# A change to a kernel

A Trainium2 kernel in raw Bass. Each change is traced through the code before it is run; then its result is given, and at the end why.

## The inputs

From the reference program:

~~~python
kernel_name = 'mk_decoder_preln_d1_seqx_r2_84d666'
~~~

The reference program's inputs, by name, type and shape:

~~~text
x: float32 [16, 100, 512]
ctx_1024: float32 [16, 722, 512]
L0_attn_WQ: float32 [512, 2048]
L0_attn_bQ: float32 [2048]
L0_attn_WK: float32 [512, 512]
L0_attn_bK: float32 [512]
L0_attn_WV: float32 [512, 2048]
L0_attn_bV: float32 [2048]
L0_attn_WO: float32 [512, 512]
L0_attn_bO: float32 [512]
L0_attn_sink_scalars: float32 [64]
L0_attn_v_nulls: float32 [64, 32]
L0_xattn_Wq: float32 [512, 512]
L0_xattn_bq: float32 [512]
L0_xattn_Wk: float32 [512, 512]
L0_xattn_bk: float32 [512]
L0_xattn_Wv: float32 [512, 512]
L0_xattn_bv: float32 [512]
L0_xattn_Wo: float32 [512, 512]
L0_xattn_bo: float32 [512]
L0_ffn_w_freq_real: float32 [512, 512]
L0_ffn_w_freq_imag: float32 [512, 512]
L0_ffn_bias: float32 [512]
~~~

## The kernel

This version passes the check below. Parts that the changes do not touch are left out, as marked.

~~~python
from contextlib import ExitStack
import numpy as np
import concourse.bass as bass
import concourse.mybir as mybir
F32 = mybir.dt.float32
F32R = mybir.dt.float32r
ALU = mybir.AluOpType
ACT = mybir.ActivationFunctionType
AX = mybir.AxisListType
B, T, D, KV = 16, 100, 512, 722
DH, NH, NBR = 32, 16, 4
CC = D // 128
# ... lines 13 to 21 left out
class At:
    def __init__(self, const, reg=None, factor=1):
        self.const, self.reg, self.factor = const, reg, factor
    def next(self, n=1):
        return At(self.const + n, self.reg, self.factor)
    def count(self, per, k):
        n = self.const * per + k
        return n if self.reg is None else self.reg * (self.factor * per) + n
def need(eng, sem, value):
    if not isinstance(value, int) or value > 0:
        eng.wait_ge(sem, value)
# ... lines 33 to 36 left out
        self.eng, self.sem, self.n = eng, sem, 0
# ... lines 38 to 48 left out
def split3(pe, out, ah, al, bh, bl, start, stop):
    pe.matmul(out, ah, bh, start=start, stop=False)
    pe.matmul(out, ah, bl, start=False, stop=False)
    return pe.matmul(out, al, bh, start=False, stop=stop)
# ... lines 53 to 57 left out
EVEN, BETWEEN, ODD = slice(0, D // 2 + 1), slice(1, D // 2), slice(D // 2 + 1, D)
class Early:
    def __init__(self, nc, A, ctx):
        self.signs_in, self.w_in = (ctx.enter_context(nc.semaphore(n)) for n in ("early_signs_in", "early_w_in"))
        self.fold_in = [ctx.enter_context(nc.semaphore(f"early_fold_in{c}")) for c in range(CC)]
        with ExitStack() as below:
            sb = lambda n, s: below.enter_context(nc.sbuf_tensor("early_" + n, s, F32))
# ... lines 65 to 68 left out
    def load(self, sp):
        A = self.A
        sp.dma_start(self.signs[:, :, :, :], A["fold_signs"]).then_inc(self.signs_in, 16)
        for c in range(CC):
            rows = slice(128 * c, 128 * c + 128)
# ... lines 74 to 79 left out
def self_program(nc, A, early, x1_dram, y3_dram):
# ... lines 81 to 89 left out
    with ExitStack() as ctx:
        sb = lambda n, s, d=F32: ctx.enter_context(nc.sbuf_tensor("sa_" + n, s, d))
        ps = lambda n, s: ctx.enter_context(nc.psum_tensor("sa_" + n, s, F32))
        sem = lambda n: ctx.enter_context(nc.semaphore("sa_" + n))
# ... lines 94 to 112 left out
        V = sb("V", [T + 1, NL, D])
# ... lines 114 to 132 left out
        s_mm, e_ready, masked = sem("s_mm"), sem("e_ready"), sem("masked")
# ... lines 134 to 136 left out
        piece = lambda n: slice(D * n, D * n + D)
        UNITS = [(A["WQ"] if n < NL else A["WK"], piece(n if n < NL else 0), WqkH, WqkL, c, piece(n))
# ... lines 139 to 169 left out
        block = ctx.enter_context(nc.Block())
# ... lines 171 to 183 left out
        def _(sp):
# ... lines 185 to 191 left out
            def body(b, cur, prev, nxt, far):
                if far:
                    need(sp, xn_ready, b.count(1, 2))
# ... lines 195 to 198 left out
                if prev:
                    if b.const == 1:
                        sp.wait_ge(null_values, NL)
                    need(sp, x1_ready, b.count(1, -1))
# ... lines 203 to 214 left out
        def _(pool):
# ... lines 216 to 221 left out
            def v_low(u):
                _, _, high, low, c, to = UNITS[u]
                pool.wait_ge(hi_made, u + 1)
                pool.tensor_tensor(low[:, c, to], stage[u % RING], high[:, c, to].bitcast(F32),
                                   ALU.subtract).then_inc(v_lo_made, 1)
            def nulls():
                pool.wait_ge(setup_in, 16 * len(SETUP))
                pool.drain()
                for n in range(NL):
                    pool.tensor_tensor(V[0:1, n, :], V[0:1, n, :], null_bias[n], ALU.subtract).then_inc(null_values, 1)
# ... lines 232 to 237 left out
            def body(b, cur, prev, nxt, far):
                bn = b.next()
# ... lines 240 to 283 left out
                if far:
                    pool.wait_ge(var_ready, b.next(2).count(1, 1))
# ... lines 286 to 289 left out
        def _(act):
            def highs(units):
                for u in units:
                    _, _, high, _, c, to = UNITS[u]
                    act.wait_ge(staged[u % RING], 16 * (u // RING + 1))
                    act.activation(high[:, c, to], stage[u % RING], ACT.Copy).then_inc(hi_made, 1)
            def null_exps():
# ... lines 297 to 305 left out
                for br in range(NL):
                    w = exp0[:, NH * br:NH * br + NH].unsqueeze(2).broadcast_to((1, NH, T))
                    last = act.activation(E[0:1, :, br, :], w, ACT.Copy)
                last.then_inc(null_weights, 1)
            def body(b, cur, prev, nxt, far):
                bn = b.next()
                def value(br):
                    act.wait_ge(v_mm, b.count(NL, br + 1))
                    act.activation(V[0:T, br, :], pp[0:T, v_bank(br), :], ACT.Copy).then_inc(v_ready, 1)
                if cur:
                    need(act, num_mm, b.count(HK, 0))
# ... lines 317 to 320 left out
                if prev:
                    need(act, y_mm, b.count(1, -1))
                    for n in range(NL):
                        act.wait_ge(rb_mm, b.count(HK * NL, HK * (n + 1 - NL)))
                        act.activation(rb[:, n, :], rb_bank[n], ACT.Copy).then_inc(rb_ready, 1)
                if nxt and not cur:
                    highs(range(CC))
                for g in range(QC // 4):
                    if cur and g == 1:
                        value(2)
                    if cur:
                        act.wait_ge(hT_mm, b.count(QC // 4, g + 1))
                        act.activation(qkTh[:, 4 * g:4 * g + 4, :], heads(pp[:, hT_bank(g), 0:4 * T], 4),
                                       ACT.Copy).then_inc(hT_hi, 1)
                    if nxt and g == 1:
                        act.wait_ge(xT_mm, bn.count(1, 1))
                        act.activation(xTh[:, :, :], heads(pt[:, 0:CC * T], CC), ACT.Copy).then_inc(xT_hi, 1)
                if nxt and not cur:
                    highs(range(CC, 3 * CC))
                for g in range(QB + 1):
                    if nxt and not cur and 0 < g < QB:
                        highs(range((g + 1) * CC + CC, (g + 2) * CC + CC))
                    if cur and g < NH // 4:
                        for h in range(4 * g, 4 * g + 4):
                            act.wait_ge(s_mm, b.count(NH, h + 1))
                            act.activation(E[0:T, h, :, :], heads(pq[0:T, h % 4, 0:NL * T], NL), ACT.Exp).then_inc(e_ready, 1)
                    if nxt and g:
                        n = g - 1
                        if n == 0:
                            need(act, hT_mm, bn.count(QC // 4, 0))
# ... lines 351 to 356 left out
        def _(dve):
            order = Order(dve, dve_order)
            then = lambda ins: order.after(order.mark(ins))
            def lows(units):
                for u in units:
                    _, _, high, low, c, to = UNITS[u]
                    dve.wait_ge(hi_made, u + 1)
                    dve.tensor_tensor(low[:, c, to], stage[u % RING], high[:, c, to].bitcast(F32),
                                      ALU.subtract).then_inc(lo_made, 1)
# ... lines 366 to 384 left out
            def body(b, cur, prev, nxt, far):
                bn = b.next()
                def rope(n):
# ... lines 388 to 397 left out
                    order.mark(dve.tensor_tensor(first, first, ta, ALU.subtract))
# ... lines 399 to 404 left out
                def normalised(n):
                    need(dve, xT_mm, n)
                    dve.wait_ge(rstd_ready, n + 1)
                    dve.tensor_scalar(xn[:, :], xin[:, :], mv[:, 0:1], rstd[:, :],
                                      ALU.subtract, ALU.mult).then_inc(xn_ready, 1)
                def low(g):
                    dve.wait_ge(hT_hi, b.count(QC // 4, g + 1))
                    dve.tensor_tensor(qkTl[:, 4 * g:4 * g + 4, :], heads(pp[:, hT_bank(g), 0:4 * T], 4),
                                      qkTh[:, 4 * g:4 * g + 4, :].bitcast(F32), ALU.subtract).then_inc(hT_lo, 1)
# ... lines 414 to 425 left out
                def turned():
# ... lines 427 to 429 left out
                    dve.tensor_tensor(xTl[:, :, :], xT[:, :, :], xTh[:, :, :].bitcast(F32), ALU.subtract).then_inc(xT_lo, 1)
# ... lines 431 to 481 left out
                if prev:
                    need(dve, x1_out, b.count(16, -16))
# ... lines 484 to 524 left out
        def _(pe):
            pe.wait_ge(ident_in, 16)
            def value(br):
                for c in range(CC):
                    if br < SV:
                        last = split3(pe, pp[0:T, v_bank(br), :], xTh[:, c, :], xTl[:, c, :],
# ... lines 531 to 535 left out
            def body(b, cur, prev, nxt, far):
                bn = b.next()
# ... lines 538 to 549 left out
                if prev:
# ... lines 551 to 554 left out
                    for n in range(NL):
                        for g in range(CC):
                            for k in range(HK):
                                rows = slice(DH * k, DH * k + DH)
# ... lines 559 to 569 left out
                if nxt:
                    pe.wait_ge(xn_ready, bn.count(1, 1))
                    need(pe, rb_ready, b.count(NL, 0))
# ... lines 573 to 592 left out
                for n in range(QB):
                    if cur:
                        for h in range(4 * n, 4 * n + 4):
                            if h < 4:
                                need(pe, num_used, b.count(NL, 0))
                            else:
                                pe.wait_ge(e_ready, b.count(NH, h - 3))
                            rows, g = slice(DH * (h % 4), DH * (h % 4) + DH), h // 4
                            q = lambda t: t[rows, g:NL * 4:4, :]
                            k = lambda t: t[rows, NL * 4 + g, :]
                            split3(pe, heads(pq[0:T, h % 4, 0:NL * T], NL), k(qkTh), k(qkTl), q(qkTh), q(qkTl),
                                   True, True).then_inc(s_mm, 1)
                    if nxt:
# ... lines 606 to 611 left out
                        cols = slice(D * n, D * n + D)
                        for c in range(CC):
                            last = split3(pe, pp[0:T, qk_bank(n), :], xTh[:, c, :], xTl[:, c, :],
# ... lines 615 to 654 left out
class Tile:
    REST = 4 * T - 3 * 128
    def __init__(self, i):
        self.i = i
        self.rest = i == 12
        self.g, self.t = divmod(i, 3)
        self.rows = 4 * self.REST if self.rest else 128
        self.dims = 128 if self.rest else 2 * DH
    def blocks(self):
        if self.rest:
            return [(DH * g, slice(self.REST * g, self.REST * (g + 1)), 3 * DH, g, slice(T - self.REST, T))
                    for g in range(4)]
        out = []
        for n in range(2):
            h = self.t + n
            lo, hi = max(128 * self.t, T * h), min(128 * self.t + 128, T * h + T)
            out.append((DH * n, slice(lo - 128 * self.t, hi - 128 * self.t), DH * h, self.g, slice(lo - T * h, hi - T * h)))
        return out
def cross_program(nc, A, early, x1_dram, y3_dram, out_dram):
    NT = 13
    STEPS = [[Tile(i) for i in range(NT)][2 * s:2 * s + 2] for s in range(7)]
# ... lines 676 to 678 left out
    HALVES = [(0, HALF), (HALF, KV - HALF)]
    KEY0 = [128 * k for k in range(KC - 1)] + [KV - 128]
# ... lines 681 to 690 left out
    with ExitStack() as ctx:
        sb = lambda n, s, d=F32: ctx.enter_context(nc.sbuf_tensor("ca_" + n, s, d))
        ps = lambda n, s: ctx.enter_context(nc.psum_tensor("ca_" + n, s, F32))
        sem = lambda n: ctx.enter_context(nc.semaphore("ca_" + n))
        chunks = lambda t, n: t.rearrange("p (c d) -> p c d", c=n)
        KH, K32, KL, V = [None, None], [None, None], [None, None], [None, None]
        def own(p):
            KH[p] = sb(f"KH{p}", [128, CC, KV], F32R)
            with ExitStack() as below:
                K32[p] = below.enter_context(nc.sbuf_tensor(f"ca_K32{p}", [128, CC, KV], F32))
            KL[p] = sb(f"KL{p}", [128, CC, KV], F32R)
            V[p] = sb(f"V{p}", [128, KC, D])
        with ExitStack() as below:
            cH0, cL0 = (below.enter_context(nc.sbuf_tensor(f"ca_{n}", [128, CC, HALF], F32R)) for n in ("cH0", "cL0"))
        own(1)
        S = [sb(f"S{r}", [128, KV]) for r in range(SLOTS)]
        W = [sb(f"W{r}", [128, KV]) for r in range(RING)]
        own(0)
        M = sb("M", [128, CC, D])
        folded, spread = early.fold["pp"], early.fold["mp"]
        WkH, WkL, WvH, WvL = (sb(n, [128, CC, D], F32R) for n in ("WkH", "WkL", "WvH", "WvL"))
        WqT, WoT = sb("WqT", [128, CC, D]), sb("WoT", [128, CC, D])
        ident = sb("ident", [128, 128])
        tail_keys = sb("tail_keys", [128, 1])
# ... lines 715 to 725 stand in the diff
        NR = sb("NR", [128, 2, T])
        ctxT = sb("ctxT", [128, CC, T])
        xin, x2 = (sb(n, [T, D]) for n in ("xin", "x2"))
        total, squares, away, rstd, center = (sb(n, [T, 1]) for n in ("total", "squares", "away", "rstd", "center"))
        xT, qT = sb("xT", [128, CC, T]), sb("qT", [128, CC, T])
        with ExitStack() as below:
            acc = below.enter_context(nc.psum_tensor("ca_acc", [128, 2 * CC, 512], F32))
        pS, pT = ps("pS", [128, 1024]), ps("pT", [128, 1024])
        pO, pF, pX = ps("pO", [128, 512]), ps("pF", [128, 2, 512]), ps("pX", [128, 512])
        scores = pS[:, SPLIT:SPLIT + KV]
        NUM, DEN = 0, 2 * T
        GROUPS = 5
        PARTS = 2 * (NT - 1) + 1
        setup_in, w_hi, w_lo = sem("setup_in"), sem("w_hi"), sem("w_lo")
        fold_made, spread_mm, spread_ready, M_mm, M_ready = (
            sem(n) for n in ("fold_made", "spread_mm", "spread_ready", "M_mm", "M_ready"))
        zeroed, bias_mm, bias_ready = sem("zeroed"), sem("bias_mm"), sem("bias_ready")
        dve_order, pool_order, act_order = sem("dve_order"), sem("pool_order"), sem("act_order")
        ctx_in, x_in, x2_free = [sem(f"ctx_in{n}") for n in range(2)], sem("x_in"), sem("x2_free")
        x1_whole = sem("x1_whole")
        ctx_hi, ctx_lo = sem("ctx_hi"), sem("ctx_lo")
        kv_mm, kv_out, k_hi, k_lo = sem("kv_mm"), sem("kv_out"), sem("k_hi"), sem("k_lo")
        total1_ready, mean1_ready, squares1_ready, rstd1_ready, xn1_ready, x1T_mm, x1T_ready = (
            sem(n) for n in ("total1_ready", "mean1_ready", "squares1_ready", "rstd1_ready", "xn1_ready", "x1T_mm",
                             "x1T_ready"))
        mean2_ready, squares2_ready, rstd2_ready, xn2_ready, x2T_mm, x2T_ready = (
# ... lines 752 to 757 stand in the diff
        pt_mm, pt_ready, o_mm, o_kept, ot_ready = (
            sem(n) for n in ("pt_mm", "pt_ready", "o_mm", "o_kept", "ot_ready"))
        y_mm, x2_ready, x2f_ready, f_mm, out_ready = (
            sem(n) for n in ("y_mm", "x2_ready", "x2f_ready", "f_mm", "out_ready"))
        SETUP = [(ident[:, :], A["ident"]), (tail_keys[:, :], A["tail_keys"]),
                 (bq[:, :], A["xbq"]), (bk[:, :], A["xbk"]), (bv[:, :], A["xbv"]),
                 (WqT[:, :, :], A["WqT"].rearrange("(c p) o -> p c o", p=128)),
                 (WoT[:, :, :], A["WoT"].rearrange("(c p) o -> p c o", p=128)),
                 (bias_o[:, :], A["xbo"][0:1, :].broadcast_to((T, D))),
                 (bias_f[:, :], A["ffn_bias"][0:1, :].broadcast_to((T, D)))]
        WSPLIT = [(WkH, WkL, c) for c in range(CC)] + [(WvH, WvL, c) for c in range(CC)]
# ... lines 769 to 772 left out
        def slot_before(b, t):
            i = b.const * NT + t.i - 1
            while slot(At(i // NT), TILES[i % NT]) != slot(b, t):
                i -= 1
            return At(i // NT), i % NT
        def before(b, t, n):
            if t.i >= n:
                return b, t.i - n
            return b.next(-1), ({0: 10, 1: 11, 2: 12, 3: 9}[t.i] if n == 4 else NT - n + t.i)
# ... lines 782 to 791 left out
        def tiles_at(s, b, par, tiles, prev, nxt):
            nb, np_ = b.next(1), 1 - par
            pb = b.next(-1)
            cur = [(b, par, t) for t in STEPS[s]] if tiles else []
            if s:
                last = [(b, par, t) for t in STEPS[s - 1]] if tiles else []
            else:
                last = [(pb, 1 - par, t) for t in STEPS[6]] if prev else []
            if s < 6:
                coming = [(b, par, t) for t in STEPS[s + 1]] if tiles else []
            else:
                coming = [(nb, np_, t) for t in STEPS[0]] if nxt else []
            if s > 1:
                old = [(b, par, t) for t in STEPS[s - 2]] if tiles else []
            else:
                old = [(pb, 1 - par, t) for t in STEPS[5 + s]] if prev else []
            if s > 2:
                older = [(b, par, t) for t in STEPS[s - 3]] if tiles else []
            else:
                older = [(pb, 1 - par, t) for t in STEPS[4 + s]] if prev else []
# ... lines 812 to 814 left out
        def group_of(t):
            if t.rest:
                return GROUPS - 1
            return t.g if t.t == 2 else None
        def slices(s, part, b, par, tiles, nxt):
            if s == 0:
                return [(b, par, n) for n in plan_of(b)[s][part]] if tiles else []
            return [(b.next(), 1 - par, n) for n in plan_of(b.next())[s][part]] if nxt else []
        def plan_of(b):
            return PLAN if b.const else FIRST_PLAN
        def slice_of(b, n):
            return (SLICES if b.const else FIRST_SLICES)[n]
        def context_of(b, half):
            return (cH, cL) if b.const or half == 0 else (cH0, cL0)
        block = ctx.enter_context(nc.Block())
        @block.sync
        def _(sp):
            def load_context(b, half):
                k0, kn = HALVES[half]
                i = b.const + 1 if b.reg is None else b.reg * b.factor + (b.const + 1)
                for piece in range(2):
                    need(sp, ctx_hi, b.next().count(4, 2 * half + piece - 1))
# ... lines 837 to 842 stand in the diff
                    for t, a in SETUP:
                        sp.dma_start(t, a).then_inc(setup_in, 16)
                    sp.wait_ge(x1_whole, 16 * B)
                if nxt:
                    need(sp, x1T_mm, b.count(1, 1))
# ... lines 848 to 853 stand in the diff
                    sp.wait_ge(x2_free, b.count(16, 0))
# ... lines 855 to 860 stand in the diff
            sp.wait_ge(x2_free, 16 * B + 16)
        @block.gpsimd
        def _(pool):
# ... lines 864 to 871 stand in the diff
            order.finish()
            def key_low(bn, pn, n):
                half, _, g = slice_of(bn, n)
                k0, kn = HALVES[half]
                i = 4 * half + g
                pool.wait_ge(k_hi, bn.count(8, i + 1))
                pool.tensor_tensor(KL[pn][:, g, k0:k0 + kn], K32[pn][:, g, k0:k0 + kn],
                                   KH[pn][:, g, k0:k0 + kn].bitcast(F32), ALU.subtract).then_inc(k_lo, 1)
            def context_low(bn, piece):
                kn, cs = HALVES[piece // 2][1], slice(2 * (piece % 2), 2 * (piece % 2) + 2)
                if piece % 2 == 0:
                    pool.wait_ge(kv_mm, bn.count(NSL, 7 * (piece // 2)))
                pool.wait_ge(ctx_hi, bn.count(4, piece + 1))
                pool.tensor_tensor(cL[:, cs, 0:kn], raw[:, piece % 2, :, 0:kn], cH[:, cs, 0:kn].bitcast(F32),
                                   ALU.subtract).then_inc(ctx_lo, 1)
            def shifts(tb, tp, t):
                r, rows = ring(t, tp), slice(0, t.rows)
                pool.wait_ge(peaked, tb.count(NT, t.i + 1))
                pool.tensor_scalar(shift[rows, r:r + 1], top[r][rows, 0:1], -SCALE, None,
                                   ALU.mult).then_inc(shift_ready, 1)
            def weights(tb, tp, t):
                r, rows = ring(t, tp), slice(0, t.rows)
                pool.wait_ge(e_ready, tb.count(NT, t.i + 1))
                pool.wait_ge(f_ready, tb.count(NT, t.i + 1))
                k = slot(tb, t)
                pool.tensor_tensor(S[k][rows, :], S[k][rows, :], W[r][rows, :], ALU.subtract).then_inc(p_ready, 1)
            def inverse(tb, tp, t):
                r, k, rows = ring(t, tp), slot(tb, t), slice(0, t.rows)
                ob, oi = slot_before(tb, t)
                need(pool, o_mm, parts_done(ob, Tile(oi)))
                pool.wait_ge(z_ready, tb.count(NT, t.i + 1))
# ... lines 903 to 906 left out
                order.after(order.mark(pool.tensor_scalar(rstd[:, :], squares[:, :], 1.0 / D, LN_EPS, ALU.mult, ALU.add)))
                order.after(order.mark(pool.tensor_tensor(rstd[:, :], rstd[:, :], minus_half[:, :], ALU.pow)))
                pool.tensor_tensor(center[:, :], away[:, :], rstd[:, :], ALU.mult).then_inc(done, 1)
            def place_output(tb, tp, t):
                n = group_of(t)
                if n is None or t.rest:
                    return
                if n == 0:
                    need(pool, y_mm, tb.count(1, 0))
                pool.wait_ge(o_kept, tb.count(GROUPS, n + 1))
                pool.tensor_tensor(ctxT[:, n, :], NR[:, 0, :], NR[:, 1, :], ALU.mult).then_inc(ot_ready, 1)
            def query_low(bn):
# ... lines 919 to 934 stand in the diff
                    cur, last, old, coming, older = tiles_at(s, b, par, tiles, prev, nxt)
                    first, second = (slices(s, part, b, par, tiles, nxt) for part in range(2))
                    if s == 0 and nxt:
                        pool.wait_ge(total1_ready, bn.count(1, 1))
                        mean(mean1_ready)
                    if s == 3 and prev:
                        pool.wait_ge(x2_ready, b.count(1, 0))
                        mean(mean2_ready)
                    for x in older:
                        place_output(*x)
                    for x in last:
                        weights(*x)
                    for x in last:
                        inverse(*x)
                    for x in cur:
                        shifts(*x)
                    if s == 5 and tiles and nxt:
                        query_low(bn)
# ... lines 953 to 958 stand in the diff
                    if s == 3 and prev:
                        pool.wait_ge(squares2_ready, b.count(1, 0))
                        scales(rstd2_ready)
                    if s in (0, 3) and tiles and nxt:
                        for piece in range(2):
                            context_low(bn, 2 * (s // 3) + piece)
                    if s == 4 and prev:
                        pool.wait_ge(xn2_ready, b.count(1, 0))
                        pool.tensor_tensor(x2[:, :], x2[:, :], bias_f[:, :], ALU.add).then_inc(x2f_ready, 1)
                    if s == 1 and prev:
                        pool.wait_ge(bias_ready, 1)
# ... lines 970 to 974 left out
        def _(pe):
            for c in range(CC):
                pe.wait_ge(fold_made, c + 1)
                for k in range(CC):
                    last = pe.matmul(acc[:, CC + k, :], folded[:, c, 128 * k:128 * k + 128], early.dft[:, c, :],
                                     start=c == 0, stop=c == CC - 1)
                    if c == CC - 1:
                        last.then_inc(spread_mm, 1)
            for c in range(CC):
                pe.wait_ge(spread_ready, c + 1)
                for k in range(CC):
                    last = pe.matmul(acc[:, k, :], early.dft[:, c, 128 * k:128 * k + 128], spread[:, c, :],
                                     start=c == 0, stop=c == CC - 1)
# ... lines 988 to 994 stand in the diff
                k0, kn = HALVES[half]
                if n % 7 == 0 or not bn.const and n == 4:
                    pe.wait_ge(ctx_lo, bn.count(4, 2 * half + 2))
                need(pe, kv_out, bn.count(NSL, n - 1))
                cH, cL = context_of(bn, half)
                for c in range(CC):
                    if kind == "K":
                        cols = slice(128 * k, 128 * k + 128)
                        last = split3(pe, pF[:, n % 2, 0:kn], WkH[:, c, cols], WkL[:, c, cols],
                                      cH[:, c, 0:kn], cL[:, c, 0:kn], c == 0, c == CC - 1)
                    else:
                        keys = slice(KEY0[k] - k0, KEY0[k] - k0 + 128)
                        last = split3(pe, pF[:, n % 2, :], cH[:, c, keys], cL[:, c, keys],
                                      WvH[:, c, :], WvL[:, c, :], c == 0, c == CC - 1)
                last.then_inc(kv_mm, 1)
            def transposed(x, done):
                for c in range(CC):
# ... lines 1012 to 1030 stand in the diff
                                      KH[tp][:, t.g, keys], KL[tp][:, t.g, keys], True, True)
                last.then_inc(s_mm, 1)
            def weights_T(tb, tp, t):
                pe.wait_ge(p_ready, tb.count(NT, t.i + 1))
                need(pe, pt_ready, tb.count(NT, t.i))
                for k in range(KC):
                    last = pe.transpose(pT[:, 128 * k:128 * k + t.rows],
                                        S[slot(tb, t)][0:t.rows, KEY0[k]:KEY0[k] + 128], ident[0:t.rows, 0:t.rows])
                last.then_inc(pt_mm, 1)
            def rest_values(tb, tp, t):
                r, n = slot(tb, t), t.rows
                pe.wait_ge(pt_ready, tb.count(NT, t.i + 1))
                pe.wait_ge(rz_ready, tb.count(NT, t.i + 1))
# ... lines 1044 to 1046 left out
                for g in range(4):
                    at = NUM + REST * g
                    for k in range(KC):
                        last = pe.matmul(pO[3 * DH:128, at:at + REST], V[tp][:, k, 128 * g + 3 * DH:128 * g + 128],
                                         PT[t.i % 2][:, k, REST * g:REST * g + REST], start=k == 0, stop=k == KC - 1)
# ... lines 1052 to 1059 left out
            def values(one, two):
                blocks = []
                for tb, tp, t in (one, two):
                    if t.i == 0:
                        pe.wait_ge(kv_out, tb.count(NSL, NSL))
                    blocks += [(tb, tp, t, x) for x in t.blocks()]
                tb, tp, t = one
                need(pe, o_kept, tb.count(GROUPS, sum(x.t == 2 for x in TILES[:t.i])))
                tb, tp, t = two
                pe.wait_ge(pt_ready, tb.count(NT, t.i + 1))
                pe.wait_ge(rz_ready, tb.count(NT, t.i + 1))
                for tb, tp, t, (_, cols, to, g, q) in blocks:
                    r, at = slot(tb, t), T * (g % 2)
                    pe.matmul(pO[to:to + DH, DEN + at + q.start:DEN + at + q.stop],
                              rZ[:, r:r + 1].broadcast_to((128, DH)), ident[:, cols], start=True, stop=True)
                for n, k in strip_order([(x[2], x[4].stop - x[4].start) for _, _, _, x in blocks]):
                    tb, tp, t, (_, cols, to, g, q) = blocks[n]
                    at = T * (g % 2)
                    last = pe.matmul(pO[to:to + DH, NUM + at + q.start:NUM + at + q.stop],
                                     V[tp][:, k, 128 * g + to:128 * g + to + DH], PT[t.i % 2][:, k, cols],
# ... lines 1080 to 1082 left out
            def body(b, par, tiles, prev, nxt):
                bn = b.next()
                for s in range(7):
                    cur, last, old, coming, older = tiles_at(s, b, par, tiles, prev, nxt)
# ... lines 1087 to 1098 left out
                    for x in slices(s, 0, b, par, tiles, nxt):
# ... lines 1100 to 1111 left out
                    if s == 2 and tiles and not prev:
                        pe.wait_ge(q_ready, bn.count(CC, CC))
# ... lines 1114 to 1117 left out
                    if s == 2 and prev:
                        if nxt:
                            pe.wait_ge(q_ready, bn.count(CC, CC))
# ... lines 1121 to 1125 left out
                    for x in slices(s, 1, b, par, tiles, nxt):
# ... lines 1127 to 1135 left out
                        pe.wait_ge(xn2_ready, b.count(1, 0))
                        transposed(xin, x2T_mm)
                    if len(old) > 1:
                        values(*old)
            each_batch(pe, body)
        @block.scalar
        def _(act):
            act.wait_ge(early.w_in, 16 * len(WSPLIT))
            for u, (wh, _, c) in enumerate(WSPLIT):
                act.activation(wh[:, c, :], early.staged[u][:, :], ACT.Copy).then_inc(w_hi, 1)
            for c in range(CC):
                act.wait_ge(spread_mm, c + 1)
# ... lines 1148 to 1154 stand in the diff
                    act.wait_ge(kv_mm, bn.count(NSL, 7 * (piece // 2)))
                act.wait_ge(ctx_in[piece % 2], bn.count(32, 16 * (piece // 2 + 1)))
                high, _ = context_of(bn, piece // 2)
                act.activation(high[:, cs, 0:kn], raw[:, piece % 2, :, 0:kn], ACT.Copy).then_inc(ctx_hi, 1)
            def keep(bn, pn, n):
                half, kind, k = slice_of(bn, n)
                act.wait_ge(kv_mm, bn.count(NSL, n + 1))
                if kind == "V":
                    scale = tail_keys[:, 0:1] if k == KC - 1 else 1.0
                    act.activation(V[pn][:, k, :], pF[:, n % 2, :], ACT.Copy, scale=scale).then_inc(kv_out, 1)
                    return
                k0, kn = HALVES[half]
# ... lines 1167 to 1169 left out
                act.activation(KH[pn][:, k, k0:k0 + kn], whole, ACT.Copy).then_inc(k_hi, 1)
            def exps_left(tb, tp, t):
                r, rows = ring(t, tp), slice(0, t.rows)
                ob, oi = before(tb, t, RING)
                act.wait_ge(picked, tb.count(NT, t.i + 1))
                act.wait_ge(shift_ready, tb.count(NT, t.i + 1))
                act.activation(W[r][rows, :], W[r][rows, :], ACT.Exp, bias=shift[rows, r:r + 1],
                               scale=SCALE).then_inc(f_ready, 1)
                need(act, rz_ready, ob.count(NT, oi + 1))
                act.activation(top[r][rows, :], top[r][rows, :], ACT.Exp, bias=shift[rows, r:r + 1],
                               scale=SCALE, accum_out=Z[rows, r:r + 1]).then_inc(z_ready, 1)
            def exps(tb, tp, t):
                r, rows = ring(t, tp), slice(0, t.rows)
                act.wait_ge(removed, tb.count(NT, t.i + 1))
                act.wait_ge(shift_ready, tb.count(NT, t.i + 1))
                act.activation(S[slot(tb, t)][rows, :], S[slot(tb, t)][rows, :], ACT.Exp, bias=shift[rows, r:r + 1],
                               scale=SCALE).then_inc(e_ready, 1)
            def keep_scores(tb, tp, t):
                ob, oi = slot_before(tb, t)
                need(act, pt_mm, ob.count(NT, oi + 1))
                act.wait_ge(s_mm, tb.count(NT, t.i + 1))
                act.activation(S[slot(tb, t)][0:t.rows, :], scores[0:t.rows, :], ACT.Copy).then_inc(s_ready, 1)
            def keep_weights_T(tb, tp, t):
                need(act, o_mm, tb.count(PARTS, 2 * (t.i - t.i % 2)))
                act.wait_ge(pt_mm, tb.count(NT, t.i + 1))
                act.activation(PT[t.i % 2][:, :, 0:t.rows], chunks(pT[:, 0:KC * 128], KC)[:, :, 0:t.rows],
                               ACT.Copy).then_inc(pt_ready, 1)
            def keep_output(tb, tp, t):
# ... lines 1198 to 1200 left out
                need(act, ot_ready, tb.count(GROUPS, n))
# ... lines 1202 to 1204 left out
                if t.rest:
                    src, out = (x[3 * DH:128, :, 0:4 * REST] for x in (src, out))
                act.activation(out, src, ACT.Copy).then_inc(o_kept, 1)
            def first_total(bn):
                act.wait_ge(x_in, bn.count(16, 16))
                need(act, xn2_ready, bn.count(1, -2))
                need(act, out_ready, bn.count(1, -2))
                act.activation(pX[0:T, :], xin[:, :], ACT.Copy, accum_out=total[:, 0:1]).then_inc(total1_ready, 1)
# ... lines 1213 to 1219 left out
            def body(b, par, tiles, prev, nxt):
                bn, pn = b.next(), 1 - par
                for s in range(7):
                    cur, last, old, coming, older = tiles_at(s, b, par, tiles, prev, nxt)
# ... lines 1224 to 1227 left out
                    for x in older:
                        if not x[2].rest:
                            keep_output(*x)
                    for x in last:
                        exps_left(*x)
                    if s == (5 if tiles else 2) and nxt:
                        need(act, s_mm, b.count(NT, NT - 1 if tiles else 0))
                        act.wait_ge(q_ready, bn.count(CC, CC))
                        for h in range(4):
                            rows = slice(DH * h, DH * h + DH)
                            act.activation(QH[rows, :, T * h:T * h + T], qT[rows, :, :], ACT.Copy).then_inc(q_hi, 1)
                    if coming:
                        keep_scores(*coming[0])
                    if s == 0 and tiles and nxt:
                        first_squares(bn)
                    if s == 3 and prev:
# ... lines 1244 to 1253 stand in the diff
                        keep_output(*old[0])
                    if s == 1 and nxt:
                        act.wait_ge(x1T_mm, bn.count(1, 1))
                        act.activation(xT[:, :, :], chunks(pX[:, 0:CC * T], CC), ACT.Copy).then_inc(x1T_ready, 1)
                    if len(old) > 1:
                        keep_weights_T(*old[1])
                    if len(coming) > 1:
                        keep_scores(*coming[1])
                    if s == 4 and prev:
                        act.wait_ge(rstd2_ready, b.count(1, 0))
                        act.activation(xin[:, :], x2[:, :], ACT.Identity, bias=center[:, 0:1],
# ... lines 1265 to 1270 left out
                    if s == 0 and not tiles and nxt:
                        first_moments(bn)
                    if s == 0 and nxt:
                        act.wait_ge(rstd1_ready, bn.count(1, 1))
                        act.activation(xin[:, :], xin[:, :], ACT.Identity, bias=center[:, 0:1],
                                       scale=rstd[:, 0:1]).then_inc(xn1_ready, 1)
                    if s == 0 and not tiles and nxt:
                        for c in range(CC):
                            act.wait_ge(M_mm, c + 1)
                            act.activation(M[:, c, :], acc[:, c, :], ACT.Copy, scale=1.0 / D).then_inc(M_ready, 1)
                    for x in slices(s, 1, b, par, tiles, nxt):
                        keep(*x)
# ... lines 1283 to 1288 stand in the diff
                            act.activation(qT[:, c, :], pX[:, T * c:T * c + T], ACT.Identity,
                                           bias=bq[:, c:c + 1]).then_inc(q_ready, 1)
                    if s == 4 and prev:
                        act.wait_ge(x2T_mm, b.count(1, 1))
                        act.activation(xT[:, :, :], chunks(pX[:, 0:CC * T], CC), ACT.Copy).then_inc(x2T_ready, 1)
                    if s in (0, 3) and tiles and nxt:
                        for piece in range(2):
                            context_high(bn, 2 * (s // 3) + piece)
                    if s == 1 and not tiles and nxt:
                        for piece in range(2):
                            context_high(bn, 2 + piece)
                    if s == 6 and prev:
                        act.wait_ge(f_mm, b.count(1, 0))
                        act.activation(x2[:, :], pX[0:T, :], ACT.Copy).then_inc(out_ready, 1)
# ... lines 1303 to 1306 left out
        def _(dve):
# ... lines 1308 to 1323 left out
                order.after(order.n)
                dve.sem_inc(fold_made, 1)
            dve.wait_ge(spread_ready, CC)
            dve.memset(pO[:, :], 0.0).then_inc(zeroed, 1)
            for u, (wh, wl, c) in enumerate(WSPLIT):
                dve.wait_ge(w_hi, u + 1)
                dve.tensor_tensor(wl[:, c, :], early.staged[u][:, :], wh[:, c, :].bitcast(F32),
                                  ALU.subtract).then_inc(w_lo, 1)
            def first_context_low(bn, piece):
                kn, cs = HALVES[piece // 2][1], slice(2 * (piece % 2), 2 * (piece % 2) + 2)
                high, low = context_of(bn, piece // 2)
                dve.wait_ge(ctx_hi, piece + 1)
# ... lines 1336 to 1351 stand in the diff
                    cur, last, old, coming, older = tiles_at(s, b, par, tiles, prev, nxt)
                    n_of = {}
                    if s == 0 and not tiles and nxt:
                        first_context_low(bn, 0)
                        first_context_low(bn, 1)
                    for tb, tp, t in cur:
                        r, rows = ring(t, tp), slice(0, t.rows)
                        ob, oi = before(tb, t, RING)
                        need(dve, z_ready, ob.count(NT, oi + 1))
                        dve.wait_ge(s_ready, tb.count(NT, t.i + 1))
                        dve.max(top[r][rows, 0:8], S[slot(tb, t)][rows, :]).then_inc(peaked, 1)
                    for k in range(TOPK // 8):
                        for tb, tp, t in cur:
                            r, rows = ring(t, tp), slice(0, t.rows)
                            if k:
                                if k == 1:
                                    dve.wait_ge(removed, tb.count(NT, t.i + 1))
# ... lines 1369 to 1371 left out
                        for tb, tp, t in cur:
                            r, rows = ring(t, tp), slice(0, t.rows)
                            eight = top[r][rows, 8 * k:8 * k + 8]
                            if k == 0:
                                ob, oi = before(tb, t, RING)
                                need(dve, p_ready, ob.count(NT, oi + 1))
                                dve.wait_ge(peaked, tb.count(NT, t.i + 1))
# ... lines 1379 to 1386 left out
                        if k == 3 and s == 1 and prev:
                            dve.wait_ge(ot_ready, b.count(GROUPS, -1))
                            dve.wait_ge(o_kept, b.count(GROUPS, 0))
                            rest = [chunks(NR[3 * DH:128, i, 0:4 * REST], 4) for i in range(2)]
                            dve.tensor_tensor(ctxT[3 * DH:128, :, T - REST:T], rest[0], rest[1],
# ... lines 1392 to 1403 left out
def program(nc, A, out):
    x1_dram = nc.dram_tensor("x1_scratch", (B, T, D), F32, kind="Internal").ap()
    y3_dram = nc.dram_tensor("y3_scratch", (B, D), F32, kind="Internal").ap()
    with ExitStack() as ctx:
# ... lines 1408 to 1410 left out
def kernel(**inputs):
# ... lines 1412 to 1433 left out
    arrays = {
# ... lines 1435 to 1437 left out
        "tail_keys": f32((np.arange(128) >= 6 * 128 - KV).reshape(128, 1)),
# ... lines 1439 to 1457 left out
~~~

## The check

Each version is built for the chip and then run in the instruction-level simulator with its race detector on. The run must end, and the outputs must be finite and agree with the reference within bounds. A version can fail by a data race, a semaphore race, a deadlock, NaN or inf, wrong values, a read of memory that it has not written, or a refusal by the build. The simulator fills memory that was never written with NaN and refuses most reads of bytes that still belong to an earlier tile.

## Change 1, to the kernel above

~~~diff
--- before.py
+++ after.py
@@ -715,11 +715,16 @@
         bq, bk, bv = (sb(n, [128, CC]) for n in ("bq", "bk", "bv"))
         bias_o, bias_f = sb("bias_o", [T, D]), sb("bias_f", [T, D])
         minus_half, minus_one = sb("minus_half", [T, 1]), sb("minus_one", [128, 1])
+        with ExitStack() as below:
+            RKH, RKL = (below.enter_context(nc.sbuf_tensor(f"ca_{n}", [128, KV], F32R)) for n in ("RKH", "RKL"))
         raw = sb("raw", [128, 2, 2, HALF])
         cH, cL = sb("cH", [128, CC, HALF], F32R), sb("cL", [128, CC, HALF], F32R)
         QH, QL = sb("QH", [128, CC, 4 * T], F32R), sb("QL", [128, CC, 4 * T], F32R)
         REST = Tile.REST
-        RH, RL = (sb(n, [128, 5 * 4 * REST], F32R) for n in ("RH", "RL"))
+        RH = sb("RH", [128, 4 * REST], F32R)
+        with ExitStack() as below:
+            R32 = below.enter_context(nc.sbuf_tensor("ca_R32", [128, 4 * REST], F32))
+        RL = sb("RL", [128, 4 * REST], F32R)
         top = [sb(f"top{r}", [128, TOPK]) for r in range(RING)]
         shift, Z, rZ = (sb(n, [128, r]) for n, r in (("shift", RING), ("Z", RING), ("rZ", SLOTS)))
         PT = [sb(f"PT{n}", [128, KC, 128]) for n in range(2)]
@@ -752,6 +757,7 @@
             sem(n) for n in ("mean2_ready", "squares2_ready", "rstd2_ready", "xn2_ready", "x2T_mm", "x2T_ready"))
         xb_in, xb_ready = sem("xb_in"), sem("xb_ready")
         q_mm, q_ready, q_hi, q_lo = sem("q_mm"), sem("q_ready"), sem("q_hi"), sem("q_lo")
+        rk_in, rq_in, r_hi, r_lo = sem("rk_in"), sem("rq_in"), sem("r_hi"), sem("r_lo")
         s_mm, s_ready, shift_ready, e_ready = sem("s_mm"), sem("s_ready"), sem("shift_ready"), sem("e_ready")
         peaked, removed = sem("peaked"), sem("removed")
         picked, f_ready, z_ready, rz_ready, p_ready = (sem(n) for n in ("picked", "f_ready", "z_ready", "rz_ready", "p_ready"))
@@ -837,6 +843,22 @@
                     need(sp, ctx_lo, b.next().count(4, 2 * half + piece - 1))
                     src = A["ctxT"][bass.ds(i, 1), 256 * piece:256 * piece + 256, k0:k0 + kn]
                     sp.dma_start(raw[:, piece, :, 0:kn], src.rearrange("o (c p) k -> p (o c) k", p=128)).then_inc(ctx_in[piece], 16)
+            def rest_queries(b):
+                sp.wait_ge(zeroed, 4)
+                need(sp, s_mm, b.count(NT, 0))
+                sp.wait_ge(q_ready, b.count(CC, CC))
+                for g in range(4):
+                    sp.dma_start(R32[DH * g:DH * g + DH, REST * g:REST * g + REST],
+                                 qT[3 * DH:128, g, T - REST:T]).then_inc(rq_in, 16)
+            def rest_keys(b, par, nxt):
+                if nxt:
+                    sp.wait_ge(ctx_hi, b.next().count(4, 4))
+                    sp.wait_ge(ctx_lo, b.next().count(4, 4))
+                sp.wait_ge(k_hi, b.count(8, 8))
+                sp.wait_ge(k_lo, b.count(8, 8))
+                for to, of in ((RKH, KH[par]), (RKL, KL[par])):
+                    for g in range(4):
+                        sp.dma_start(to[DH * g:DH * g + DH, :].bitcast(F32), of[3 * DH:128, g, :].bitcast(F32)).then_inc(rk_in, 16)
             def body(b, par, tiles, prev, nxt):
                 if nxt and not tiles:
                     load_context(b, 0)
@@ -848,6 +870,8 @@
                     if tiles:
                         sp.wait_ge(x2T_mm, b.count(1, 0) if prev else 1)
                     sp.dma_start(xin[:, :], batch_of(x1_dram, b, 1)).then_inc(x_in, 16)
+                if tiles:
+                    rest_queries(b)
                 if nxt and tiles:
                     load_context(b, 0)
                 if prev:
@@ -855,6 +879,8 @@
                     sp.dma_start(x2[:, :], batch_of(x1_dram, b, -1)).then_inc(xb_in, 16)
                 if nxt:
                     load_context(b, 1)
+                if tiles:
+                    rest_keys(b, par, nxt)
             sp.sem_inc(x2T_mm, 1)
             sp.sem_inc(x2_free, 16)
             each_batch(sp, body)
@@ -864,8 +890,8 @@
             for i in range(B):
                 pool.dma_start(x1_dram[i], y3_dram[i:i + 1, :].broadcast_to((T, D)),
                                accum_op=ALU.add).then_inc(x1_whole, 16)
-            for t in (QH[:, :, :], QL[:, :, :], RH[:, :], RL[:, :]):
-                pool.memset(t.bitcast(F32), 0.0).then_inc(zeroed, 1)
+            for t in (QH[:, :, :].bitcast(F32), QL[:, :, :].bitcast(F32), R32[:, :]):
+                pool.memset(t, 0.0).then_inc(zeroed, 1)
             order = Order(pool, pool_order)
             order.mark(pool.memset(minus_half[:, :], -0.5))
             order.mark(pool.memset(minus_one[:, :], -1.0))
@@ -919,16 +945,11 @@
                 pool.drain()
                 for h in range(4):
                     rows, cols = slice(DH * h, DH * h + DH), slice(T * h, T * h + T)
-                    pool.wait_ge(q_hi, bn.count(5, h + 1))
-                    need(pool, q_lo, bn.count(5, h))
+                    pool.wait_ge(q_hi, bn.count(4, h + 1))
+                    need(pool, q_lo, bn.count(4, h))
                     pool.tensor_tensor(QL[rows, :, cols], qT[rows, :, :], QH[rows, :, cols].bitcast(F32),
                                        ALU.subtract).then_inc(q_lo, 1)
-                pool.wait_ge(q_hi, bn.count(5, 5))
-                pool.wait_ge(q_lo, bn.count(5, 4))
-                pool.tensor_tensor(chunks(RL[3 * DH:128, :], 4)[:, :, 0:REST], qT[3 * DH:128, :, T - REST:T],
-                                   chunks(RH[3 * DH:128, :], 4)[:, :, 0:REST].bitcast(F32),
-                                   ALU.subtract).then_inc(q_lo, 1)
-                pool.wait_ge(q_lo, bn.count(5, 5))
+                pool.wait_ge(q_lo, bn.count(4, 4))
             def body(b, par, tiles, prev, nxt):
                 bn, pn = b.next(), 1 - par
                 for s in range(7):
@@ -953,6 +974,9 @@
                     for x in first + second:
                         if slice_of(x[0], x[2])[1] == "K":
                             key_low(*x)
+                    if s == 2 and tiles:
+                        pool.wait_ge(r_hi, b.count(1, 1))
+                        pool.tensor_tensor(RL[:, :], R32[:, :], RH[:, :].bitcast(F32), ALU.subtract).then_inc(r_lo, 1)
                     if s == 0 and nxt:
                         pool.wait_ge(squares1_ready, bn.count(1, 1))
                         scales(rstd1_ready)
@@ -988,7 +1012,7 @@
                     if c == CC - 1:
                         last.then_inc(M_mm, 1)
             pe.wait_ge(setup_in, 16 * len(SETUP))
-            pe.wait_ge(zeroed, 5)
+            pe.wait_ge(zeroed, 4)
             pe.wait_ge(w_lo, len(WSPLIT))
             def project(bn, pn, n):
                 half, kind, k = slice_of(bn, n)
@@ -1012,19 +1036,19 @@
                     last = pe.transpose(pX[:, T * c:T * c + T], x[:, 128 * c:128 * c + 128], ident[0:T, 0:T])
                 last.then_inc(done, 1)
             def score(tb, tp, t):
-                if t.i == 0 or t.rest:
-                    pe.wait_ge(q_lo, tb.count(5, 5 if t.rest else 4))
-                if t.t == 0 or t.rest:
-                    pe.wait_ge(k_lo, tb.count(8, 5 + min(t.g, 3)))
+                if t.rest:
+                    pe.wait_ge(r_lo, tb.count(1, 1))
+                    pe.wait_ge(rk_in, tb.count(128, 128))
+                if t.i == 0:
+                    pe.wait_ge(q_lo, tb.count(4, 4))
+                if t.t == 0 and not t.rest:
+                    pe.wait_ge(k_lo, tb.count(8, 5 + t.g))
                 need(pe, s_ready, tb.count(NT, t.i))
                 parts = [(slice(0, 512 - SPLIT), slice(SPLIT, 512)), (slice(512 - SPLIT, KV), slice(512, KV + SPLIT))]
                 for keys, cols in parts:
                     out = pS[0:t.rows, cols]
                     if t.rest:
-                        for g in range(4):
-                            rows = slice(t.rows * g, t.rows * g + t.rows)
-                            last = split3(pe, out, RH[:, rows], RL[:, rows], KH[tp][:, g, keys], KL[tp][:, g, keys],
-                                          g == 0, g == 3)
+                        last = split3(pe, out, RH[:, :], RL[:, :], RKH[:, keys], RKL[:, keys], True, True)
                     else:
                         rows = slice(128 * t.t, 128 * t.t + 128)
                         last = split3(pe, out, QH[:, t.g, rows], QL[:, t.g, rows],
@@ -1148,7 +1172,7 @@
                 act.activation(spread[:, c, :], acc[:, CC + c, :], ACT.Copy).then_inc(spread_ready, 1)
             act.wait_ge(setup_in, 16 * len(SETUP))
             act.wait_ge(w_lo, len(WSPLIT))
-            act.wait_ge(zeroed, 5)
+            act.wait_ge(zeroed, 4)
             def context_high(bn, piece):
                 kn, cs = HALVES[piece // 2][1], slice(2 * (piece % 2), 2 * (piece % 2) + 2)
                 if piece % 2 == 0 and bn.const:
@@ -1244,10 +1268,6 @@
                         act.wait_ge(mean2_ready, b.count(1, 0))
                         act.activation(pX[0:T, :], x2[:, :], ACT.Square, bias=away[:, 0:1],
                                        accum_out=squares[:, 0:1]).then_inc(squares2_ready, 1)
-                    if s == (5 if tiles else 2) and nxt:
-                        need(act, s_mm, b.count(NT, NT if tiles else 0))
-                        act.activation(chunks(RH[3 * DH:128, :], 4)[:, :, 0:REST], qT[3 * DH:128, :, T - REST:T],
-                                       ACT.Copy).then_inc(q_hi, 1)
                     for x in slices(s, 0, b, par, tiles, nxt):
                         keep(*x)
                     if len(old) == 1:
@@ -1283,6 +1303,9 @@
                     if s == 2 and prev:
                         act.wait_ge(y_mm, b.count(1, 0))
                         act.activation(x2[:, :], pX[0:T, :], ACT.Copy, accum_out=total[:, 0:1]).then_inc(x2_ready, 1)
+                    if s == 1 and tiles:
+                        act.wait_ge(rq_in, b.count(64, 64))
+                        act.activation(RH[:, :], R32[:, :], ACT.Copy).then_inc(r_hi, 1)
                     if s == 1 and nxt:
                         act.wait_ge(q_mm, bn.count(1, 1))
                         for c in range(CC):
@@ -1336,16 +1359,12 @@
                 dve.tensor_tensor(low[:, cs, 0:kn], raw[:, piece % 2, :, 0:kn], high[:, cs, 0:kn].bitcast(F32),
                                   ALU.subtract).then_inc(ctx_lo, 1)
             def first_query_low():
-                dve.wait_ge(zeroed, 5)
+                dve.wait_ge(zeroed, 4)
                 for h in range(4):
                     rows, cols = slice(DH * h, DH * h + DH), slice(T * h, T * h + T)
                     dve.wait_ge(q_hi, h + 1)
                     dve.tensor_tensor(QL[rows, :, cols], qT[rows, :, :], QH[rows, :, cols].bitcast(F32),
                                       ALU.subtract).then_inc(q_lo, 1)
-                dve.wait_ge(q_hi, 5)
-                dve.tensor_tensor(chunks(RL[3 * DH:128, :], 4)[:, :, 0:REST], qT[3 * DH:128, :, T - REST:T],
-                                  chunks(RH[3 * DH:128, :], 4)[:, :, 0:REST].bitcast(F32),
-                                  ALU.subtract).then_inc(q_lo, 1)
             def body(b, par, tiles, prev, nxt):
                 bn, pb = b.next(), b.next(-1)
                 for s in range(7):
~~~

### Trace

1. Hunks in order.
- Allocation: `RKH`, `RKL` [128, 722] F32R enter `below`, which closes before `raw` is allocated. `RH` shrinks to [128, 64]; `R32` shares an address with `RL` [128, 64].
- Semaphores: `rk_in`, `rq_in`, `r_hi`, `r_lo`.
- Sync: `rest_queries` (4 DMAs, qT to R32) and `rest_keys` (8 DMAs, KH/KL to RKH/RKL), with their places in `body`.
- Pool: three memsets instead of four; `q_hi`/`q_lo` per batch 5 to 4; the RL subtract moves to s == 2.
- PE: `zeroed` 5 to 4; the rest score becomes one split3 per part, with new waits.
- ACT: `zeroed` 4; the RH copy from qT is removed, and a full RH copy from R32 is added at s == 1.
- DVE: `zeroed` 4; `first_query_low` loses its fifth part.

2. Arithmetic. REST = 400 - 384 = 16, so 4*REST = 64 = `t.rows` of tile 12. R32 rows 32g..32g+31, columns 16g..16g+15 receive `qT[3 * DH:128, g, T - REST:T]`. RKH rows 32g.. receive `of[3 * DH:128, g, :]`. The 128-row contraction then gives output row 16g+q only group g's head-3 product, if all other R32 entries are zero. `blocks()` for the rest tile puts group g at columns 16g, head dims from 96, queries from T-16. These agree. One split3 with start and stop True replaces four accumulated ones.

3. Do the zeros survive, since RL lies on R32? `pool.memset(t, 0.0)` covers R32 once. Each batch RH = Copy(R32), zero off the diagonal, and RL = R32 - RH is 0 - 0 there. The next batch's DMAs rewrite exactly the four diagonal blocks. Off-diagonal bytes stay zero in every trip. RH and RL are written whole before PE reads them, so losing their memsets leaves nothing unwritten.

4. `zeroed`: QH, QL and R32 on pool give 3, and the DVE memset of pO gives 1. The total of 4 matches all the printed waits, so no partial count is waited for. Sync also waits for 4 before its first write into R32.

5. Size of the overlay: does RKH/RKL reach past raw? Seven slices per half, four of them K, leave three V slices per half. KEY0 = 0, 128, 256 must end within half 0, and 384 must start in half 1, so HALF = 384. raw is 2*2*384*4 = 6144 bytes; two RK buffers are 2*2888 = 5776 bytes. Both lie inside raw even if each is rounded to 32 bytes (5824). Total space falls, as RH and RL lose about 2 KiB together.

6. Writing RK over raw. In body b, raw carries context b+1. `rest_keys` follows both `load_context` calls and waits `ctx_hi` and `ctx_lo` at `b.next().count(4, 4)`: all four pieces rounded by ACT and subtracted. ACT waits on `ctx_in` before reading, so raw's DMAs have landed too. Trip b = 0: both reach 8, which pool's s == 3 pieces complete. Last trip b = 15 has nxt false, but sync had already waited for context 15 in `rest_keys(14)`, and nothing loads raw afterwards.

7. Writing raw over RK. Body b+1 runs `rest_queries(b+1)` before `load_context(b+1, 0)`, with `need(sp, s_mm, b.count(NT, 0))`, that is 13(b+1). Tile 12 of batch b is scored ahead of tile 0 of b+1 (STEPS[6] comes before the next STEPS[0]), so that value includes its RK reads. For b = 15 there is no load, but `rest_keys(15)` comes after s_mm 195, so RK of batch 14 is free. The order holds.

8. Does qT change under the DMA? ACT writes qT for b+1 at s == 1 with `activation(qT[:, c, :] ...)`. The new ACT block stands before it and waits `rq_in` at `b.count(64, 64)`: 4 DMAs of 16, full count. The Trainium skill's DMA page says only the full count means landed; here it is full for all four together. The DMA's read is complete before qT is overwritten, and its source was ready by `q_ready` at b.count(4, 4).

9. R32/RL/RH reuse. The DMA for b+1 starts after s_mm 13(b+1), so PE has read RH and RL of batch b. ACT's RH write follows `rq_in`, hence that same wait. Pool's in-place subtract follows `r_hi`, hence ACT's R32 read. PE waits `r_lo`. Each link carries a semaphore.

10. KH and KL as DMA sources: `k_hi` and `k_lo` at b.count(8, 8) cover all writes. They are rewritten for b+2 in body b+1. Before that, ACT in body b runs `keep_scores` on tile 12, which waits s_mm, which follows PE's wait on `rk_in` at 128(b+1) = 8*16 per batch. So the copies have landed before ACT overwrites KH or K32, and pool's later KL write follows ACT's k_hi. Tile 12 also has t.t == 0, but `not t.rest` keeps it from asking for k_lo 5+4 = 9.

11. Deadlock? In body b sync now stops in `rest_queries` on things from body b-1 (scores, q_ready), after the x_in load. ACT's s == 1 wait is therefore met without anything later in body b. `rest_keys` stops until context pieces at s == 3 and keys from s == 0 or before. PE needs `rk_in` only when tile 12 is coming, at s == 5, and r_lo comes from pool at s == 2. Sync's next-body xin load waits for x2T at s == 4 of body b, later than `rest_keys` in any case. Context at s == 3 does not need the rest score. In the opening body tiles is false, so no new wait runs; b = 0 asks s_mm for 0, which `need` skips. The closing prev-only body also skips all new blocks. No cycle appears.

12. Are the counts of 4 consistent? ACT's loop over h increments `q_hi` four times; pool waits h+1 and then 4; DVE increments `q_lo` four times in the first body; PE tile 0 waits 4. QH rewriting keeps its wait on s_mm NT-1, and tile 12 no longer reads QH's companions from that copy. The qT reads by pool finish before tile 0's score through q_lo, and ACT's `keep_scores` carries that onward before the next qT write. Left-out lines could hold another use of these counts; none is printed.

13. Legality. The DMAs are issued from sync, F32 to F32 in both cases. The bitcasts avoid the cast that the Trainium skill's DMA page restricts to GpSimd when the destination is float32r. KH and KL bits are already stored as F32R, so a bit copy preserves them. SBUF slices take partitions from dim 0 only. Pool touches SBUF only. Partition starts are 0, 32, 64, 96. The remaining doubt is whether the build minds an F32R matmul operand whose bytes come from an F32-typed DMA; the Trainium skill does not say. QH is already partly zeroed through an F32 view, which is only a partial likeness.

14. Semaphore races: can two batches' increments meet one wait? `rq_in` for b+1 is issued after s_mm 13(b+1), which follows r_lo, r_hi and ACT's earlier `rq_in` wait. `rk_in` for b+1 follows PE's wait for batch b in the same way. Both stay separate.

15. Weighing. No ordering, count or value fault follows from the printed lines. The riskiest access is the RK overlay on raw, closed by the `ctx_hi`/`ctx_lo` waits on one side and `need(sp, s_mm, b.count(NT, 0))` ahead of `load_context` on the other. The forecast is a pass, with a small remainder for the build's view of the F32R operands and for left-out lines.

Verdict before the run: it passes the check (chance of passing: 83 in 100).

### Result

The version read memory that it had not written, or went out of bounds.

~~~text
RuntimeError: Attempt to read data for sbuf tensor ca_R32 (id: 107) accessed memory that's potentially conflicting with
  - ca_RL (line 692, 
~~~

## Trying a fix

The refused read is of `ca_R32`. The tensor it conflicts with is `ca_RL`, and line 692 belongs to that second name; the message is cut before the reading instruction. The change enters `R32` in `below` and allocates `RL` on the same bytes. In a batch, pool writes `RL[:, :]` whole, so all 64 columns then belong to `RL`. The next `rest_queries` rewrites only four blocks of 32 partitions by 16 columns, yet `act.activation(RH[:, :], R32[:, :], ACT.Copy)` reads everything. The other zeros were last written through `RL`, so that read is likely the one refused. Step 3 checked values, not ownership. `K32` differs: its columns are rewritten before reading. The zeros must persist in memory nobody else writes. A separate `R32` supplies that without a memset and new waits per batch.

~~~diff
--- before.py
+++ after.py
@@ -723,6 +723,5 @@
         REST = Tile.REST
         RH = sb("RH", [128, 4 * REST], F32R)
-        with ExitStack() as below:
-            R32 = below.enter_context(nc.sbuf_tensor("ca_R32", [128, 4 * REST], F32))
+        R32 = sb("R32", [128, 4 * REST])
         RL = sb("RL", [128, 4 * REST], F32R)
         top = [sb(f"top{r}", [128, TOPK]) for r in range(RING)]
~~~

`RL` no longer takes bytes of `R32`, so the zeros of the one memset stay owned by `R32`, and each batch replaces only the four blocks. The waits through `r_hi`, `r_lo` and `s_mm` still order every reuse. The patch adds 256 bytes per partition, against 2048 freed by the smaller `RH` and `RL`, so space is no concern. `RKH` and `RKL` on `raw` are rewritten where read. Shifted addresses, left-out lines or a later hidden fault remain possible. Chance of passing: 86 in 100.

The patched version passed the check.

The pass confirms that the alias of `R32` and `RL` was the fault; the patched version was not run on a chip. The patch ends the refusal by removing the alias. The instructions compute the same values as before, so the patch answers the checker; the printed lines show no wrong value on a chip that it would mend. It gives up that overlay, 256 bytes per partition, and adds no wait. The try's sentence that the zeros "must persist in memory nobody else writes" is too strict: a fresh memset of `R32` in each batch, ordered by waits, would also meet the rule. Its statement that `K32`'s "columns are rewritten before reading" rests on left-out lines, since no write of `K32` is printed.

## Why change 1 failed

The deciding rule is stated with the check: most reads are refused where their bytes still belong to another tensor's write, whatever value they hold. Before the change `RH` and `RL` were tensors of their own. Each was zeroed once, later work rewrote parts of them under the same names, and the rounding read `qT` directly, so no zero changed owner.

On a chip the off-diagonal words should be 0 - 0 = 0, and semaphores order the accesses, so only the checker objects (not run).

The trace in hindsight. Step 3 asked the right question, whether the zeros survive, and closed on "RL = R32 - RH is 0 - 0 there". That settles the values, but not under which name the bytes were last written. Everything needed was printed: where the two tensors are allocated, the single memset, and the slices that the DMAs fill, a quarter of what is then read.

Step 9 followed semaphores through the same alias and also missed ownership. The step 15 ranking named the `RKH`/`RKL` overlay on `raw` as riskiest. Its sizes and waits were counted rightly, and it survives in the patched version: the eight DMAs rewrite `RKH` and `RKL` whole before each read.

Step 12's remark about "QH's companions" has no clear meaning; the old rest score used `RH` and `RL`, not `QH`.

To carry over. When two tensors share an address, within one loop trip or across trips, check that every byte read under one name was written again under that name since the last write under the other; equal values do not satisfy this checker.
